# A change to a kernel

A Trainium2 kernel in raw Bass. Each change is traced through the code before it is run; then its result is given, and at the end why.

## The inputs

From the reference program:

~~~python
kernel_name = 'mk_decoder_postln_d1_seqx_r4_9ea57d'
~~~

The reference program's inputs, by name, type and shape:

~~~text
x: float32 [8, 256, 512]
ctx_2048: float32 [8, 256, 512]
mask_BxS2_ik0: int32 [8, 256]
L0_attn_W_Q: float32 [16, 512, 128]
L0_attn_W_K: float32 [16, 512, 128]
L0_attn_W_V: float32 [16, 512, 128]
L0_attn_W_O: float32 [16, 128, 512]
L0_attn_b_Q: float32 [16, 128]
L0_attn_b_K: float32 [16, 128]
L0_attn_b_V: float32 [16, 128]
L0_attn_b_O: float32 [512]
L0_xattn_Wq: float32 [512, 512]
L0_xattn_bq: float32 [512]
L0_xattn_Wk: float32 [512, 512]
L0_xattn_bk: float32 [512]
L0_xattn_Wv: float32 [512, 512]
L0_xattn_bv: float32 [512]
L0_xattn_Wo: float32 [512, 512]
L0_xattn_bo: float32 [512]
L0_xattn_ln_gamma: float32 [512]
L0_xattn_ln_beta: float32 [512]
L0_xattn_residual_scale: float32 []
L0_ffn_w1: float32 [2048, 512]
L0_ffn_b1: float32 [2048]
L0_ffn_gamma: float32 [2048]
L0_ffn_beta: float32 [2048]
L0_ffn_w2: float32 [512, 2048]
L0_ffn_b2: float32 [512]
~~~

## The kernel

This version passes the check below. Parts that the changes do not touch are left out, as marked.

~~~python
from contextlib import ExitStack
import concourse.bass as bass
from concourse import mybir
F32 = mybir.dt.float32
F32R = mybir.dt.float32r
BF16 = mybir.dt.bfloat16
I32 = mybir.dt.int32
ALU = mybir.AluOpType
ACT = mybir.ActivationFunctionType
AX_X = mybir.AxisListType.X
P = 128
def decoder_layer(nc, T, out):
    B, S, D = T["x"].shape
    HEADS = T["w_self"].shape[0] * 2
    GROUPS = HEADS // 2
    TILES = B * S // P
    PAIRS = B // 2
    CH = D // P
    UNITS = GROUPS * PAIRS * 2
    W = 2 * S
    LW = 3 * P
    SELF_SCALE = 1.0 / float(P) ** 0.5
# ... lines 23 to 29 stand in the diff
    ctx = ExitStack()
    with ctx:
        def sem(name):
            return ctx.enter_context(nc.semaphore(name))
        def keep(name, shape, dt=F32):
            return ctx.enter_context(nc.sbuf_tensor(name, shape, dt))
# ... lines 36 to 51 stand in the diff
        x2_ready = sem("x2_ready")
        x_maxed = sem("x_maxed")
        out_done = sem("out_done")
        shared_sems = {}
        ahead = {}
# ... lines 57 to 86 left out
def wait(eng, sem, value):
    if isinstance(value, int) and value <= 0:
        return
    eng.wait_ge(sem, value)
def self_attention(nc, T, env, keep):
# ... lines 92 to 100 stand in the diff
    psQ, psK, psV, psO, psS0, psS1, psT, psZ = bank
    psS = (psS0, psS1)
    with ExitStack() as ctx:
        def sem(name):
            return keep.enter_context(nc.semaphore(name))
        def sb(name, shape, dt=F32):
            return ctx.enter_context(nc.sbuf_tensor(name, shape, dt))
# ... lines 108 to 143 left out
        env["shared_sems"]["v_proj"] = v_proj
# ... lines 145 to 155 left out
        pT_ready = sem("pT_ready")
        z_mm = sem("z_mm")
        zh_ready = sem("zh_ready")
# ... lines 159 to 168 stand in the diff
            return not isinstance(t, int) or 0 <= t - lag < UNITS
# ... lines 170 to 176 stand in the diff
                emit(t, t % 8, None)
        def group(t, k, i, back=0):
            if i is None:
                return (t - back) // 8
            return i + (LAG + (k - LAG) % 8 - back) // 8
# ... lines 182 to 189 left out
        def sync(sp):
# ... lines 191 to 196 left out
            for dst, src, done in windows[:1] + stages[:2] + consts[:3] + stages[2:STG] + consts[3:] + windows[1:2]:
                sp.dma_start(dst, src).then_inc(done, 16)
            sp.dma_start(b1[:, 0, :], T["b1"].rearrange("(p k) -> p k", p=P)).then_inc(b1_in, 16)
            for n in range(STG, PIECES):
                sp.wait_ge(w_ready, n - STG + 1)
                dst, src, done = stages[n]
# ... lines 203 to 209 stand in the diff
            sp.wait_ge(b1_out, 16)
            for row, count in ((0, 3), (3, 2), (5, 1)):
# ... lines 212 to 221 stand in the diff
                for n, (ah, al, bh, bl) in enumerate(pairs):
                    pe.matmul(ps, ah, bh, start=n == 0, stop=False)
                    pe.matmul(ps, ah, bl, start=False, stop=False)
                    last = pe.matmul(ps, al, bh, start=False, stop=n == len(pairs) - 1)
                return last
# ... lines 227 to 238 left out
            def project_v(t, k):
# ... lines 240 to 243 left out
                for j in range(2):
# ... lines 245 to 247 left out
                    last = three(psV[:, j * 256:(j + 1) * 256],
# ... lines 249 to 259 left out
            def turn(u, b):
# ... lines 261 to 264 left out
                for n in range(3):
                    last = pe.transpose(psT[:, n * P:(n + 1) * P], p[:, b, n * P:(n + 1) * P], ident[:])
                last.then_inc(turned, 1)
            def mix(u, k, b):
                h, w = k % 2, k // 2
                pe.wait_ge(pT_ready, u * 2 + b + 1)
                if b == 0:
                    pe.wait_ge(v_ready, (u - h) + 2)
                    wait(pe, z_ready, u)
# ... lines 274 to 276 left out
                last = pe.matmul(psZ[:, o + P:o + S], v[:, w % 2, 2 * b + 1, h * P:(h + 1) * P],
# ... lines 278 to 283 stand in the diff
                    pe.wait_ge(z_ready, t - 2)
                    if w == 0:
                        pe.wait_ge(w_ready, (t - 4) + (O1 + 1))
                if isinstance(n, int) and n + j > 2 * UNITS - 8:
                    pe.wait_ge(qk_turned, 2 * UNITS)
# ... lines 289 to 295 left out
            def emit(t, k, i):
                odd = k % 2 == 1
                if live(t, 1):
                    score(t - 1, k - 1, 0)
                    score(t - 1, k - 1, 1)
                if live(t, 2):
                    turn(t - 2, 0)
                if live(t, 0):
                    project(t, k, 0)
                if live(t, 2):
                    turn(t - 2, 1)
                if odd and o_live(t, k):
                    output(t, k, 0)
                if live(t, 0):
                    project(t, k, 1)
                if odd and o_live(t, k):
                    output(t, k, 1)
                if live(t, 2):
                    mix(t - 2, (k - 2) % 8, 0)
                    mix(t - 2, (k - 2) % 8, 1)
                if not odd and o_live(t, k):
                    output(t, k, 0)
                if live(t, 0):
# ... lines 319 to 324 stand in the diff
                for c in range(CH):
                    dve.wait_ge(x_rounded, w * CH + c + 1)
                    tok = slice(w * W, (w + 1) * W)
                    nc.vector.tensor_tensor(x_lo[:, c, tok], acc[:, w * CH + c, :], x_hi[:, c, tok].bitcast(F32),
                                            ALU.subtract).then_inc(x_split, 1)
            def split_bias():
# ... lines 331 to 333 left out
                nc.vector.tensor_tensor(b1[:, 1, :], b1[:, 0, :], b1_parts[:, 0, :], ALU.subtract).then_inc(b1_split, 1)
                dve.wait_ge(b1_split, 2)
                nc.vector.tensor_copy(b1_parts[:, 1, :], b1[:, 1, :]).then_inc(b1_split, 1)
                dve.wait_ge(b1_split, 3)
# ... lines 338 to 348 stand in the diff
                nc.vector.scalar_tensor_tensor(s[:, b, :], psS[b][:, 0:LW], SELF_SCALE, tri[:],
                                               ALU.mult, ALU.mult).then_inc(s_ready, 1)
                dve.wait_ge(s_ready, u * 2 + b + 1)
                wait(dve, e_ready, (u - 1) * 2 + b + 1)
                nc.vector.tensor_reduce(neg_max[:, b, 0:1], s[:, b, 0:P], AX_X, ALU.max, negate=True,
                                        apply_absolute_value=True)
                nc.vector.tensor_reduce(neg_max[:, b, 1:2], s[:, b, P:LW], AX_X, ALU.max, negate=True,
                                        apply_absolute_value=True).then_inc(max_ready, 1)
            def rope(t, k, which, g2):
                ps = (psQ, psK)[which]
                dve.wait_ge(qk_proj, t * 2 + which + 1)
                wait(dve, qk_ready, (t - 1) * 2 + which + 1)
                bias = qk_bias[:, which, g2]
                for o, i, tab, dst in ((slice(0, P), slice(0, P), cos, rope_a),
# ... lines 363 to 365 left out
                    last = nc.vector.scalar_tensor_tensor(
# ... lines 367 to 396 left out
            def add_output(t, k, j):
                n, w, first = o_tiles(t, k)
                if isinstance(t, int) and t == 4 and j == 0:
                    dve.wait_ge(acc_in, 16)
                dve.wait_ge(o_mm, n + j + 1)
                wait(dve, o_added, n + j)
                tile = acc[:, 4 * w + first + j, :]
                nc.vector.tensor_tensor(tile, o_bank(n + j)[:, :], tile, ALU.add).then_inc(o_added, 1)
            def emit(t, k, i):
                odd = k % 2 == 1
                if live(t, 1):
                    mask_and_max(t - 1, 0)
                    mask_and_max(t - 1, 1)
                if live(t, 3):
                    z_low(t - 3, (k - 3) % 8)
                if live(t, 1):
                    v_out(t - 1, (k - 1) % 8, v_bias[:, bass.ds(group(t, k, i, 1) * 256, 256)])
                if odd and live(t, 5):
                    add_output(t - 1, (k - 1) % 8, 1)
                if live(t, 0):
                    rope(t, k, 0, bass.ds(group(t, k, i) * 2 + k % 2, 1))
                if odd and o_live(t, k):
                    add_output(t, k, 0)
                if live(t, 1):
                    times_sign(t - 1, 0)
                    times_sign(t - 1, 1)
                if live(t, 0):
                    rope(t, k, 1, bass.ds(group(t, k, i) * 2 + k % 2, 1))
                if live(t, 1):
                    invert(t - 1, 0)
                    invert(t - 1, 1)
                if odd and o_live(t, k):
                    add_output(t, k, 1)
                if not odd and o_live(t, k):
# ... lines 431 to 436 stand in the diff
                act.wait_ge(xT_in[w], 16)
                for c in range(CH):
                    nc.scalar.copy(x_hi[:, c, w * W:(w + 1) * W], acc[:, w * CH + c, :]).then_inc(x_rounded, 1)
            def abs_and_sign(u, b):
                act.wait_ge(s_ready, u * 2 + b + 1)
                wait(act, p_ready, (u - 1) * 2 + b + 1)
# ... lines 443 to 461 left out
            def z_high(u, k):
                h, w = k % 2, k // 2
                act.wait_ge(z_mm, u + 1)
                if h == 0:
                    wait(act, o_mm, (u - 4) * 2 + 4)
                nc.scalar.copy(z_hi[:, w % 2, h, :], psZ[:, :]).then_inc(zh_ready, 1)
# ... lines 468 to 473 stand in the diff
                    for n in (Q0, K0):
# ... lines 475 to 492 left out
            def emit(t, k, i):
                if i is not None:
                    next_pieces(t, k, i)
                if live(t, 3):
                    z_high(t - 3, (k - 3) % 8)
                if live(t, 1):
                    abs_and_sign(t - 1, 0)
                if live(t, 2):
                    take_turned(t - 2, 0)
                if live(t, 1):
                    exps(t - 1, 0)
                    abs_and_sign(t - 1, 1)
                    exps(t - 1, 1)
                if live(t, 2):
                    take_turned(t - 2, 1)
                if live(t, 1):
                    totals(t - 1, 0)
# ... lines 510 to 516 stand in the diff
                nc.gpsimd.tensor_tensor(w_lo[:, n, :], stage[:, n % STG, :], w_hi[:, n, :].bitcast(F32),
                                        ALU.subtract).then_inc(w_ready, 1)
            def add_rope(t, k, which):
                pool.wait_ge(qk_turned, t * 2 + which + 1)
                wait(pool, scores, (t - 2) * 2 + 2)
                nc.gpsimd.tensor_tensor(qk[:, k % 2, which, :], rope_a[:, which, :], rope_b[:, which, :],
                                        ALU.add).then_inc(qk_ready, 1)
            def norm(u, b):
                pool.wait_ge(inv_ready, u * 2 + b + 1)
                for rows, cols in ((0, slice(0, P)), (1, slice(P, LW))):
                    n = cols.stop - cols.start
                    last = nc.gpsimd.tensor_tensor(p[:, b, cols], p[:, b, cols],
# ... lines 529 to 540 left out
            def emit(t, k, i):
                if i is not None:
                    next_pieces(t, k)
                if isinstance(t, int) and t == 0:
                    split_low(Q1, 0)
                    add_rope(t, k, 0)
                    split_low(K1, 0)
                    add_rope(t, k, 1)
                    split_low(O0, 0)
                    split_low(O1, 0)
                elif live(t, 0):
                    add_rope(t, k, 0)
                    add_rope(t, k, 1)
                if live(t, 1):
                    norm(t - 1, 0)
                    norm(t - 1, 1)
# ... lines 557 to 560 left out
def cross_attention(nc, T, env, keep):
    (acc, ident, bank, o_added, x2_ready, B, CH, D, S, TILES, CROSS_SCALE, LN_EPS, UNITS) = (env[n] for n in (
        "acc ident bank o_added x2_ready B CH D S TILES CROSS_SCALE LN_EPS UNITS").split())
    xmax, x_maxed = env["xmax"], env["x_maxed"]
    K_, V_, Q_, O_ = 0, 4, 8, 12
    PIECES, STG = 16, 4
    HEADS_IN = 4
    H = P // HEADS_IN
# ... lines 569 to 571 left out
    v_proj = env["shared_sems"]["v_proj"]
    with ExitStack() as ctx:
        def sem(name):
            return keep.enter_context(nc.semaphore(name))
        def sb(name, shape, dt=F32):
            return ctx.enter_context(nc.sbuf_tensor(name, shape, dt))
# ... lines 578 to 603 left out
        ones = sb("ones", [P, H])
        gamma = sb("gamma", [P, D])
        beta = sb("beta", [P, D])
# ... lines 607 to 618 left out
        small_in = sem("xsmall_in")
# ... lines 620 to 631 left out
        kq_out = sem("kq_out")
# ... lines 633 to 644 left out
        o_mm = sem("xo_mm")
# ... lines 646 to 660 left out
        env["shared_sems"].update(kq_mm=kq_mm, kq_out=kq_out, x1_kept=x1_kept, c_ready=c_ready, xw_ready=w_ready,
                                  wo_ready=wo_ready, xo_mm=o_mm)
        ahead = env["ahead"]
# ... lines 664 to 697 left out
        def tensor(pe):
# ... lines 699 to 790 left out
            def emit(b, par):
                for i in range(CH):
                    if live(b):
                        score(b, par, i)
                    if i == 2 and live(b + 1):
                        turn_x(b + 1, 0)
                        turn_x(b + 1, 1)
                    pb, pc = before(b, i)
                    if live(pb):
                        mix(pb, par if i else 1 - par, pc)
                    if i in (1, 2) and live(b, 1):
# ... lines 802 to 809 stand in the diff
        def vector(dve):
            dve.wait_ge(o_added, ATTEND_DONE)
            dve.wait_ge(small_in, SMALL)
            nc.vector.memset(ones[:], 1.0)
# ... lines 814 to 913 left out
            def x2_max(b):
                for j in range(2):
                    dve.wait_ge(x2_ready, b * 2 + j + 1)
                    nc.vector.tensor_reduce(xmax[:, bass.ds(b * 2 + j, 1)], acc[:, tile_at(b, j), :], AX_X, ALU.max,
                                            apply_absolute_value=True).then_inc(x_maxed, 1)
            def emit(b, par):
                for i in range(CH):
                    if live(b):
                        clip(b, i)
                    if i == 2 and live(b + 1):
                        take_x(b + 1, 0)
# ... lines 925 to 932 stand in the diff
                            nc.vector.tensor_tensor(w_lo[:, n, :], stage[:, n % STG, :],
                                                    w_hi[:, n, :].bitcast(F32), ALU.subtract).then_inc(wo_ready, 1)
# ... lines 935 to 960 left out
        def scalar(act):
# ... lines 962 to 1005 left out
            def emit(b, par):
                for i in range(CH):
                    if live(b):
                        exps(b, par, i, (0, 1))
                    nb, npar = b + 1, 1 - par
                    if i == 2 and live(nb):
                        round_x(nb, 0)
                        round_x(nb, 1)
                    if i < 2 and live(nb):
                        take_k(nb, npar, 2 * i)
                    if live(b):
                        exps(b, par, i, (2, 3))
                    if i == 3 and live(nb):
                        take_q(nb, npar, 1)
                    pb, pc = before(b, i)
                    if live(pb):
                        round_o(pb, par if i else 1 - par, pc)
                    if live(nb):
                        if i < 2:
                            take_k(nb, npar, 2 * i + 1)
                        elif i == 2:
                            take_q(nb, npar, 0)
                            keep_x(nb, 0)
                            keep_x(nb, 1)
                        else:
                            for o in (2, 3):
                                take_q(nb, npar, o)
                    if i == 3 and live(b + 2):
                        if not (isinstance(b, int) and b + 2 == 0):
                            round_c(b + 2)
# ... lines 1036 to 1043 stand in the diff
                pool.wait_ge(w_rounded, n + 1)
                nc.gpsimd.tensor_tensor(w_lo[:, n, :], stage[:, n % STG, :], w_hi[:, n, :].bitcast(F32),
                                        ALU.subtract).then_inc(w_ready, 1)
            def split_c(b):
                pool.wait_ge(c_rounded, b + 1)
                nc.gpsimd.tensor_tensor(c_lo[:], c_raw[:], c_hi[:].bitcast(F32), ALU.subtract).then_inc(c_ready, 1)
# ... lines 1050 to 1087 left out
            def emit(b, par):
                for i in range(CH):
                    if i == 3 and live(b, 2):
                        root(2, b - 2, (x2_ready, (b - 2) * 2))
                    if live(b):
                        sum_e(b, i)
                    pb, pc = before(b, i)
                    if live(pb):
                        split_o(pb, par if i else 1 - par, pc)
                    if i == 0 and live(b, 2):
                        finish_y(b - 2, par)
                    if i == 1 and live(b + 1):
                        root(0, b + 1, (x1_ready, (b + 1) * 2))
                    if i == 2:
                        if live(b + 2):
                            if not (isinstance(b, int) and b + 2 == 0):
                                add_bias(b + 2)
                        if live(b, 1):
                            root(1, b - 1, (scaled, b - 1))
                    if i == 3:
                        if live(b + 2):
                            if not (isinstance(b, int) and b + 2 == 0):
                                split_c(b + 2)
            bodies(pool, emit)
# ... lines 1112 to 1151 stand in the diff
        xr = sb("xr", [P, 3, TILES])
        gsum = sb("gsum", [P, 2, 2])
# ... lines 1154 to 1161 left out
        ystats = sb("ystats", [P, 2, 6])
        ymv = sb("ymv", [P, 2, 2])
# ... lines 1164 to 1176 stand in the diff
            return 0 <= t < TILES
        def load_weights(sp):
            sems = env["shared_sems"]
            sp.wait_ge(sems["kq_mm"], B * 8)
            sp.wait_ge(sems["c_ready"], B)
# ... lines 1182 to 1212 stand in the diff
                n = 5 * (t - 1) + 4
                if live(t - 3):
                    pe.wait_ge(s["hT_ready"], (t - 3) * 4 + 2)
                for c in range(CH):
                    last = pe.transpose(psT[n % 3][:, c * P:(c + 1) * P], xs[:, t % 2, c * P:(c + 1) * P], ident[:])
                last.then_inc(s["x_turned"], 1)
            def up(t, f):
# ... lines 1220 to 1226 stand in the diff
                if f % 2 == 0 and t > 0:
                    pe.wait_ge(s["gelu_ready"], (t - 1) * 2 + f // 2 + 1)
                cols = slice(f * 512, (f + 1) * 512)
                for c in range(CH):
                    pe.matmul(psH[f], xT[:, t % 2, c, :], w1[:, c, cols], start=c == 0, stop=False)
                pe.matmul(psH[f], rT[:, t, :], bias_rows[:, cols], start=False, stop=True).then_inc(s["f1"], 1)
            def turn_h(t, g):
# ... lines 1234 to 1244 left out
                for c in range(4):
                    k = 4 * g + c
                    last = pe.transpose(psT[n % 3][:, c * P:(c + 1) * P], hn[:, t % 3, k * P:(k + 1) * P], ident[:])
# ... lines 1248 to 1254 stand in the diff
                    if k % 4 == 0:
                        pe.wait_ge(s["hT_ready"], t * 4 + k // 4 + 1)
                    last = pe.matmul(psO, hT[:, t % 2, k, :], w2[:, k, :], start=k == 0, stop=k == FCH - 1)
                last.then_inc(s["f2"], 1)
            pe.wait_ge(s["fconsts"], 1)
# ... lines 1260 to 1262 left out
            for t in range(-1, TILES + 2):
# ... lines 1264 to 1268 left out
                if live(t + 1):
# ... lines 1270 to 1351 stand in the diff
            dve.wait_ge(s["x_guarded"], 1)
            nc.vector.reciprocal(xsc[:], xg[:]).then_inc(s["x_scaled"], 1)
            nc.vector.tensor_scalar(xd[:], xg[:], w_mean[:, 0:1], None, ALU.mult).then_inc(s["x_guarded"], 1)
            dve.wait_ge(s["x_guarded"], 2)
            nc.vector.reciprocal(xr[:, 0, :], xd[:]).then_inc(s["r_set"], 1)
# ... lines 1357 to 1360 left out
            nc.vector.tensor_tensor(xr[:, 1, :], xr[:, 0, :], recips[:, :, 0], ALU.subtract).then_inc(s["r_set"], 1)
# ... lines 1362 to 1365 left out
            nc.vector.tensor_tensor(xr[:, 2, :], xr[:, 1, :], recips[:, :, 3], ALU.subtract).then_inc(s["r_set"], 1)
            dve.wait_ge(s["r_set"], 3)
            nc.vector.tensor_copy(recips[:, :, 5], xr[:, 2, :]).then_inc(s["r_split"], 1)
            def mean(t):
# ... lines 1370 to 1373 left out
                nc.vector.tensor_scalar(nm[:, p:p + 1], gsum[:, p, 0:1], gsum[:, p, 1:2], -1.0 / F, ALU.add, ALU.mult
                                        ).then_inc(s["mean_ready"], 1)
            def scale_gamma(t):
# ... lines 1377 to 1383 stand in the diff
                nc.vector.scalar_tensor_tensor(hn[:, t % 3, :], h[:, p, :], nm[:, p:p + 1], gamma[:], ALU.add, ALU.mult
# ... lines 1385 to 1429 left out
            for t in range(-1, TILES + 3):
# ... lines 1431 to 1438 left out
                if live(t + 1):
# ... lines 1440 to 1453 stand in the diff
                if t > 1:
                    act.wait_ge(s["u_ready"], t - 1)
                p = t % 2
                nc.scalar.activation(h[:, p, half * 1024:(half + 1) * 1024], psum[:, half * 1024:(half + 1) * 1024],
                                     ACT.Gelu, scale=xd[:, t:t + 1], accum_out=gsum[:, p, half:half + 1]
# ... lines 1459 to 1471 left out
            def take_h(t, g):
# ... lines 1473 to 1476 left out
                nc.scalar.activation(hT[:, t % 2, 4 * g:4 * g + 4, :].rearrange("p c n -> p (c n)"), psT[n % 3],
                                     ACT.Identity, bias=nrnd[:]).then_inc(s["hT_ready"], 1)
# ... lines 1479 to 1486 stand in the diff
                if live(t):
# ... lines 1488 to 1554 left out
def kernel(**inputs):
# ... lines 1556 to 1560 left out
    B, S, D = x.shape
    H, _, E = a["L0_attn_W_Q"].shape
    C = D // P
# ... lines 1564 to 1582 left out
    arrays = {
# ... lines 1584 to 1586 left out
        "qk_bias": np.stack([a["L0_attn_b_Q"][:, even_odd].T, a["L0_attn_b_K"][:, even_odd].T], axis=1),
        "v_bias": a["L0_attn_b_V"].reshape(-1),
        "cos": np.concatenate([cos, cos]),
# ... lines 1590 to 1597 stand in the diff
        "ctxT": a["ctx_2048"].reshape(B, S, C, P).transpose(0, 3, 2, 1),
        "mask": a["mask_BxS2_ik0"].reshape(B * S // P, P).T,
        "xq_bias": a["L0_xattn_bq"].reshape(C, P).T, "xk_bias": a["L0_xattn_bk"].reshape(C, P).T,
# ... lines 1601 to 1605 left out
    feeds, T = {}, {}
    for name, value in arrays.items():
        value = np.ascontiguousarray(value)
        feeds[name + "_dram"] = value
        T[name] = nc.dram_tensor(name + "_dram", value.shape, mybir.dt.from_np(value.dtype), kind="ExternalInput").ap()
# ... lines 1611 to 1615 left out
~~~

## The check

Each version is built for the chip and then run in the instruction-level simulator with its race detector on. The run must end, and the outputs must be finite and agree with the reference within bounds. A version can fail by a data race, a semaphore race, a deadlock, NaN or inf, wrong values, a read of memory that it has not written, or a refusal by the build. The simulator fills memory that was never written with NaN and refuses most reads of bytes that still belong to an earlier tile.

## Change 1, to the kernel above

~~~diff
--- before.py
+++ after.py
@@ -23,7 +23,8 @@
     XH = 16
     XD = D // XH
     CROSS_SCALE = 1.0 / float(XD) ** 0.5
-    F = T["w1"].shape[2]
+    F = T["gamma1"].shape[0]
+    W_PIECES, W_COLS = T["w_ffn"].shape[0], T["w_ffn"].shape[2]
     FCH = F // P
     LN_EPS = 1e-5
     ROUND = 1.5 * 2.0 ** 23
@@ -36,16 +37,18 @@
         acc = keep("acc", [P, TILES, D])
         ident = keep("ident", [P, P])
         ones = keep("fones", [P, P])
-        w_part = keep("w_part", [P, 2, 4])
+        w_part = keep("w_part", [P, W_PIECES])
         w_sum = keep("w_sum", [P, 2])
         w_mean = keep("w_mean", [P, 2])
         w_inv = keep("w_inv", [P, 2])
         rnd = keep("rnd", [P, 1])
+        nrnd = keep("nrnd", [P, 1])
+        w_signs = nc.dram_tensor("w_signs", [W_PIECES, P, W_COLS], BF16, kind="Internal").ap()
         psum = ctx.enter_context(nc.psum_tensor("psum", [P, 8 * 512], F32))
         bank = [psum[:, i * 512:(i + 1) * 512] for i in range(8)]
         xmax = keep("xmax", [P, TILES])
-        recips = keep("recips", [P, TILES, P], BF16)
-        bias_rows = keep("bias_rows", [P, F], BF16)
+        recips = keep("recips", [P, TILES, 6], BF16)
+        bias_rows = keep("bias_rows", [6, F], BF16)
         const_in = sem("const_in")
         acc_in = sem("acc_in")
         o_added = sem("o_added")
@@ -92,9 +95,13 @@
     (acc, ident, bank, const_in, acc_in, o_added, UNITS, CH, D, W, S, LW, PAIRS, GROUPS, TILES,
      SELF_SCALE) = (env[n] for n in (
          "acc ident bank const_in acc_in o_added UNITS CH D W S LW PAIRS GROUPS TILES SELF_SCALE").split())
-    F, recips, bias_rows = (env[n] for n in "F recips bias_rows".split())
+    (F, recips, bias_rows, W_PIECES, W_COLS, w_part, w_sum, w_mean, w_inv, ones, rnd, nrnd, w_signs, ROUND) = (
+        env[n] for n in ("F recips bias_rows W_PIECES W_COLS w_part w_sum w_mean w_inv ones rnd nrnd w_signs "
+                         "ROUND").split())
     LAG = 5
     PIECES = 8
+    W_EPS = 1e-5
+    SCALED_IN = 4
     Q0, K0, V0, V1, Q1, K1, O0, O1 = range(8)
     QP, KP, OP = (Q0, Q1), (K0, K1), (O0, O1)
     STG = 4
@@ -159,10 +166,21 @@
         z_ready = sem("z_ready")
         o_mm = sem("o_mm")
         b1_in = sem("b1_in")
-        rows_clear = sem("rows_clear")
         b1_out = sem("b1_out")
         env["shared_sems"]["rows_in"] = rows_in = sem("rows_in")
         b1_split = sem("b1_split")
+        w_raw = sb("w_raw", [P, 2, W_COLS])
+        w_sign = sb("w_sign", [P, W_COLS], BF16)
+        raw_in = [sem(f"raw_in{i}") for i in range(2)]
+        w_consts = sem("w_consts")
+        w_totalled = sem("w_totalled")
+        w_folded = sem("w_folded")
+        w_meant = sem("w_meant")
+        w_meaned = sem("w_meaned")
+        w_inverted = sem("w_inverted")
+        w_shifted = sem("w_shifted")
+        w_signed = sem("w_signed")
+        env["shared_sems"]["w_kept"] = w_kept = sem("w_kept")
         b1 = sb("b1", [P, 3, F // P])
         b1_parts = sb("b1_parts", [P, 3, F // P], BF16)
         def live(t, lag):
@@ -170,7 +188,12 @@
         def slots(eng, emit):
             for t in range(LAG):
                 emit(t, t % 8, None)
-            with eng.Fori(0, GROUPS - 1) as i:
+            with eng.Fori(0, SCALED_IN) as i:
+                for j in range(LAG, LAG + 8):
+                    emit(i * 8 + j, j % 8, i)
+            for j in range(LAG, LAG + 8):
+                emit(SCALED_IN * 8 + j, j % 8, SCALED_IN)
+            with eng.Fori(SCALED_IN + 1, GROUPS - 1) as i:
                 for j in range(LAG, LAG + 8):
                     emit(i * 8 + j, j % 8, i)
             for t in range(UNITS - 8 + LAG, UNITS + LAG):
@@ -203,7 +226,6 @@
                 sp.dma_start(dst, src).then_inc(done, 16)
             for dst, src, done in windows[2:]:
                 sp.dma_start(dst, src).then_inc(done, 16)
-            sp.wait_ge(rows_clear, 1)
             sp.wait_ge(b1_split, 5)
             pieces = nc.dram_tensor("b1_pieces", [3, F], BF16, kind="Internal").ap()
             sp.dma_start(pieces.rearrange("c (p k) -> p c k", p=P), b1_parts[:]).then_inc(b1_out, 16)
@@ -212,10 +234,40 @@
                 sp.dma_start(bias_rows[row:row + count, :], pieces[0:count, :]).then_inc(rows_in, 16)
             sp.wait_ge(x_split, TILES)
             sp.dma_start(acc[:], T["x"].rearrange("b (j p) d -> p (b j) d", p=P)).then_inc(acc_in, 16)
-            with sp.Fori(1, GROUPS) as g:
-                for n in range(PIECES):
+            def load_group(g, pieces):
+                for n in pieces:
                     sp.wait_ge(w_ready, g * PIECES + (n - STG + 1))
                     sp.dma_start(stage[:, n % STG, :], T["w_self"][g, n]).then_inc(stage_in[n % STG], 16)
+            def load_raw(q, buf):
+                sp.dma_start(w_raw[:, buf, :], T["w_ffn"][q]).then_inc(raw_in[buf], 16)
+            def keep_signs(q):
+                sp.wait_ge(w_signed, q + 1)
+                sp.dma_start(w_signs[q], w_sign[:]).then_inc(w_kept, 16)
+            load_raw(0, 0)
+            load_raw(1, 1)
+            for g in range(1, GROUPS):
+                load_group(g, range(4))
+                if g - 1 > SCALED_IN:
+                    for r in range(2):
+                        q = (g - 2 - SCALED_IN) * 6 + r + 2
+                        keep_signs(q)
+                        load_raw(q + 2, r)
+                load_group(g, range(4, PIECES))
+                if g - 1 < SCALED_IN:
+                    for q in range(4 * g - 4, 4 * g):
+                        sp.wait_ge(w_totalled, q + 1)
+                        load_raw((q + 2) % W_PIECES, q % 2)
+                elif g - 1 == SCALED_IN:
+                    for q in range(2):
+                        keep_signs(q)
+                        load_raw(q + 2, q % 2)
+                else:
+                    for r in range(2, 6):
+                        q = (g - 2 - SCALED_IN) * 6 + r + 2
+                        keep_signs(q)
+                        load_raw(q + 2, q % 2)
+            for q in range(W_PIECES - 2, W_PIECES):
+                keep_signs(q)
         def tensor(pe):
             def three(ps, pairs):
                 last = None
@@ -278,6 +330,10 @@
                                  pT[:, b, S:LW], start=False, stop=True)
                 if b == 1:
                     last.then_inc(z_mm, 1)
+            def total_weights():
+                pe.wait_ge(w_folded, 2)
+                pe.wait_ge(w_consts, 1)
+                pe.matmul(psT[:, LW:LW + 2], ones[:], w_sum[:], start=True, stop=True).then_inc(w_meant, 1)
             def output(t, k, j):
                 n, w, first = o_tiles(t, k)
                 if j == 0 and first == 0:
@@ -319,6 +375,8 @@
                     project_v(t, k)
                 if not odd and o_live(t, k):
                     output(t, k, 1)
+                if isinstance(t, int) and i == SCALED_IN and k == 7:
+                    total_weights()
             slots(pe, emit)
         def vector(dve):
             def split_x(w):
@@ -338,11 +396,24 @@
                 nc.vector.tensor_tensor(b1[:, 2, :], b1[:, 1, :], b1_parts[:, 1, :], ALU.subtract).then_inc(b1_split, 1)
                 dve.wait_ge(b1_split, 4)
                 nc.vector.tensor_copy(b1_parts[:, 2, :], b1[:, 2, :]).then_inc(b1_split, 1)
-            nc.vector.memset(recips[:], 0.0)
-            nc.vector.memset(bias_rows[:], 0.0).then_inc(rows_clear, 1)
+            nc.vector.memset(ones[:], 1.0)
+            nc.vector.memset(rnd[:], ROUND)
+            nc.vector.memset(nrnd[:], -ROUND).then_inc(w_consts, 1)
             split_x(0)
             split_bias()
             dve.wait_ge(const_in, 96)
+            def fold_weights():
+                dve.wait_ge(w_totalled, W_PIECES)
+                half = W_PIECES // 2
+                for n in range(2):
+                    nc.vector.tensor_reduce(w_sum[:, n:n + 1], w_part[:, n * half:(n + 1) * half], AX_X, ALU.add
+                                            ).then_inc(w_folded, 1)
+            def scale_weights():
+                dve.wait_ge(w_meant, 1)
+                nc.vector.tensor_scalar(w_mean[:], psT[:, LW:LW + 2], 1.0 / (W_PIECES // 2 * W_COLS * P), W_EPS,
+                                        ALU.mult, ALU.max).then_inc(w_meaned, 1)
+                dve.wait_ge(w_meaned, 1)
+                nc.vector.reciprocal(w_inv[:], w_mean[:]).then_inc(w_inverted, 1)
             def mask_and_max(u, b):
                 dve.wait_ge(scores, u * 2 + b + 1)
                 wait(dve, abs_ready, (u - 1) * 2 + b + 1)
@@ -431,6 +502,10 @@
                     add_output(t, k, 0)
                 if isinstance(t, int) and t < PAIRS - 1:
                     split_x(t + 1)
+                if isinstance(t, int) and i == SCALED_IN and k == 6:
+                    fold_weights()
+                if isinstance(t, int) and i == SCALED_IN and k == 0:
+                    scale_weights()
             slots(dve, emit)
         def scalar(act):
             def round_x(w):
@@ -468,6 +543,34 @@
             def round_piece(g, n):
                 act.wait_ge(stage_in[n % STG], g * (PIECES // STG * 16) + (n // STG + 1) * 16)
                 nc.scalar.copy(w_hi[:, n, :], stage[:, n % STG, :]).then_inc(w_rounded, 1)
+            def total_piece(q):
+                act.wait_ge(raw_in[q % 2], (q // 2 + 1) * 16)
+                nc.scalar.activation(w_sign[:], w_raw[:, q % 2, :], ACT.Abs, accum_out=w_part[:, q:q + 1]
+                                     ).then_inc(w_totalled, 1)
+            def sign_piece(q):
+                if q == 0:
+                    act.wait_ge(w_consts, 1)
+                    act.wait_ge(w_inverted, 1)
+                act.wait_ge(raw_in[q % 2], (W_PIECES // 2 + q // 2 + 1) * 16)
+                of = q // (W_PIECES // 2)
+                raw = w_raw[:, q % 2, :]
+                nc.scalar.activation(raw, raw, ACT.Identity, scale=w_inv[:, of:of + 1], bias=rnd[:]
+                                     ).then_inc(w_shifted, 1)
+                act.wait_ge(w_shifted, q + 1)
+                wait(act, w_kept, q * 16)
+                nc.scalar.activation(w_sign[:], raw, ACT.Sign, bias=nrnd[:]).then_inc(w_signed, 1)
+            def ffn_pieces(t, k, i):
+                if i is None:
+                    if t in (UNITS - 3, UNITS - 2):
+                        sign_piece(W_PIECES - 2 + t - (UNITS - 3))
+                elif i < SCALED_IN:
+                    if k in (6, 1, 2, 3):
+                        total_piece(i * 4 + (6, 1, 2, 3).index(k))
+                elif i == SCALED_IN:
+                    if k in (2, 3):
+                        sign_piece(k - 2)
+                elif k in (5, 6, 1, 2, 3, 4):
+                    sign_piece((i - SCALED_IN - 1) * 6 + 2 + (5, 6, 1, 2, 3, 4).index(k))
             def next_pieces(t, k, i):
                 if k == 7:
                     act.wait_ge(qk_proj, (t - 1) * 2 + 2)
@@ -510,7 +613,9 @@
                     totals(t - 1, 1)
                 if isinstance(t, int) and t + 2 < PAIRS:
                     round_x(t + 2)
-            slots(act, emit)
+                ffn_pieces(t, k, i)
+            for t in range(UNITS + LAG):
+                emit(t, t % 8, (t - LAG) // 8 if LAG <= t < UNITS - 8 + LAG else None)
         def gpsimd(pool):
             def split_low(n, g_done):
                 pool.wait_ge(w_rounded, g_done + (n + 1))
@@ -802,8 +907,6 @@
                         output(b - 1, 1 - par, i - 1)
                     if live(b + 1):
                         PARTS[i](b + 1)
-                    if isinstance(b, int):
-                        ahead["tensor"](pe, b, i)
             bodies(pe, emit)
         def tile_at(b, j):
             return b * 2 + j
@@ -925,8 +1028,6 @@
                         take_x(b + 1, 1)
                     if i == 3 and live(b + 1):
                         take_mask(b + 1, 1 - par)
-                    if isinstance(b, int):
-                        ahead["vector"](dve, b, i)
                     if isinstance(b, int) and b == -1 and i == 2:
                         for n in range(O_, PIECES):
                             dve.wait_ge(w_rounded, n + 1)
@@ -1036,8 +1137,6 @@
                     if isinstance(b, int) and b == -1 and i < 2:
                         for n in range((Q_, O_)[i], (Q_, O_)[i] + 4):
                             round_piece(n)
-                    if isinstance(b, int):
-                        ahead["scalar"](act, b, i)
             bodies(act, emit)
         def gpsimd(pool):
             def split_low(n):
@@ -1112,40 +1211,32 @@
         return {"sync": sync, "tensor": tensor, "vector": vector, "scalar": scalar, "gpsimd": gpsimd}
 def feed_forward(nc, T, out, env, keep):
     (acc, ident, bank, psum, x2_ready, out_done, B, CH, D, F, FCH, TILES, LN_EPS, ROUND, ones, w_part, w_sum, w_mean,
-     w_inv, rnd, xmax, recips, bias_rows) = (env[n] for n in (
+     w_inv, rnd, nrnd, w_signs, xmax, recips, bias_rows) = (env[n] for n in (
          "acc ident bank psum x2_ready out_done B CH D F FCH TILES LN_EPS ROUND ones w_part w_sum w_mean w_inv rnd "
-         "xmax recips bias_rows").split())
-    QUARTER = D * F // P // 4
+         "nrnd w_signs xmax recips bias_rows").split())
     QMAX = 127.0
     EPS = 1e-5
     psH, psT, psO = bank[0:4], bank[4:7], bank[7]
-    psW = (bank[5], bank[0])
     with ExitStack() as ctx:
         def sem(name):
             return keep.enter_context(nc.semaphore(name))
         def sb(name, shape, dt=F32):
             return ctx.enter_context(nc.sbuf_tensor(name, shape, dt))
-        raw1 = sb("raw1", [P, 3, QUARTER])
+        w1 = sb("w1", [P, CH, F], BF16)
+        gamma = sb("gamma1", [P, F])
         spare = sb("fspare", [P, F])
-        raw2 = sb("raw2", [P, 3, QUARTER])
-        gamma = sb("gamma1", [P, F])
-        raw_last = sb("raw_last", [P, 2, QUARTER])
-        w_raw = [[raw1[:, 0, :], raw1[:, 1, :], raw1[:, 2, :], raw_last[:, 0, :]],
-                 [raw2[:, 0, :], raw2[:, 1, :], raw2[:, 2, :], raw_last[:, 1, :]]]
-        w1 = sb("w1", [P, CH, F], BF16)
         w2 = sb("w2", [P, FCH, D], BF16)
         beta = sb("beta1", [P, F])
+        xs = sb("xs", [P, 2, D])
+        yb = sb("yb", [P, 2, D])
+        hn = sb("hn", [P, 3, F])
         b2 = sb("b2", [P, D])
         h = sb("h", [P, 2, F])
-        hn = raw1
         hT = sb("hT", [P, 2, FCH, P], BF16)
-        xs = sb("xs", [P, 2, D])
         xT = sb("xT", [P, 2, CH, P], BF16)
-        rT = sb("rT", [P, TILES, P], BF16)
+        rT = sb("rT", [6, TILES, P], BF16)
         ident_b = sb("ident_b", [P, P], BF16)
-        yb = sb("yb", [P, 2, D])
         m_half = sb("fm_half", [P, 1])
-        nrnd = sb("nrnd", [P, 1])
         xg = sb("xg", [P, TILES])
         xsc = sb("xsc", [P, TILES])
         xd = sb("xd", [P, TILES])
@@ -1164,13 +1255,12 @@
         yv = sb("yv", [P, 2])
         yr = sb("yr", [P, 2])
         ym = sb("ym", [P, 2])
-        names = ("w_totals w2_totals w_folded w_meant w_meaned w_inverted w_shifted w_cut w_quantised w2_quantised "
-                 "fconsts x_guarded x_scaled r_set r_split r_turned rT_ready xs_ready x_turned xT_ready f1 "
+        names = ("fconsts x_guarded x_scaled r_set r_split r_turned rT_ready xs_ready x_turned xT_ready f1 "
                  "gelu_ready mean_ready u_ready squared vared rooted hn_ready h_maxed h_guarded h_scaled d2_ready "
                  "rounded h_turned hT_ready f2 acc_biased y_ready y_stat y_aggr y_guarded y_rooted y_centred "
                  "y_normed").split()
         s = {n: sem("f_" + n) for n in names}
-        w_in = [[sem(f"w{n + 1}_in{c}") for c in range(4)] for n in range(2)]
+        w_in = [sem(f"w{n + 1}_in") for n in range(2)]
         small_in = {n: sem(n + "_in") for n in ("gamma1", "beta1", "b2")}
         out_done2 = [out_done, sem("out_done1")]
         def live(t):
@@ -1182,31 +1272,24 @@
             sp.wait_ge(sems["x1_kept"], TILES)
             sp.wait_ge(sems["xw_ready"], 12)
             sp.wait_ge(sems["wo_ready"], CH)
-            for n, name in enumerate(("w1", "w2")):
-                whole = T[name].rearrange("p a b -> p (a b)")
-                for c in range(4):
-                    sp.dma_start(w_raw[n][c], whole[:, c * QUARTER:(c + 1) * QUARTER]).then_inc(w_in[n][c], 16)
-            sp.wait_ge(sems["xo_mm"], TILES)
-            sp.dma_start(gamma[:], T["gamma1"].partition_broadcast(P)).then_inc(small_in["gamma1"], 16)
+            half = w_signs.shape[0] // 2
+            sp.wait_ge(sems["w_kept"], w_signs.shape[0] * 16)
+            for n, w in enumerate((w1, w2)):
+                sp.dma_start(w[:].rearrange("p a b -> p (a b)").rearrange("p (n k) -> p n k", n=half),
+                             w_signs[n * half:(n + 1) * half].rearrange("n p k -> p n k")).then_inc(w_in[n], 16)
+            for dst, src in ((gamma, "gamma1"), (beta, "beta1"), (b2, "b2")):
+                sp.dma_start(dst[:], T[src].partition_broadcast(P)).then_inc(small_in[src], 16)
         def sync(sp):
-            sp.wait_ge(x2_ready, TILES)
-            for dst, src in ((beta, "beta1"), (b2, "b2")):
-                sp.dma_start(dst[:], T[src].partition_broadcast(P)).then_inc(small_in[src], 16)
             for t in range(TILES):
                 sp.wait_ge(s["y_normed"], t + 1)
                 sp.dma_start(T["out"][t], yb[:, t % 2, :]).then_inc(out_done2[t % 2], 16)
             for done in out_done2:
                 sp.wait_ge(done, TILES // 2 * 16)
-        def total_weight(pe, n):
-            if n == 0:
-                pe.wait_ge(env["shared_sems"]["kq_out"], B * 8)
-            pe.wait_ge(s["w_folded"], n + 1)
-            pe.matmul(psW[n][:, 0:1], ones[:], w_sum[:, n:n + 1], start=True, stop=True).then_inc(s["w_meant"], 1)
         def tensor(pe):
             def turn_recips(j):
                 ps = psH[j].bitcast(BF16)
                 for i in range(4):
-                    last = pe.transpose(ps[:, i * P:(i + 1) * P], recips[:, 4 * j + i, :], ident_b[:])
+                    last = pe.transpose(ps[0:6, i * P:(i + 1) * P], recips[:, 4 * j + i, :], ident_b[:])
                 last.then_inc(s["r_turned"], 1)
             def turn_x(t):
                 pe.wait_ge(s["xs_ready"], t + 1)
@@ -1220,7 +1303,7 @@
                 if f == 0:
                     pe.wait_ge(s["xT_ready"], t + 1)
                     if t == 0:
-                        pe.wait_ge(s["w_quantised"], 1)
+                        pe.wait_ge(w_in[0], 16)
                 if t == 0:
                     pe.wait_ge(s["rT_ready"], 4)
                     pe.wait_ge(env["shared_sems"]["rows_in"], 3 * 16)
@@ -1248,7 +1331,7 @@
                 last.then_inc(s["h_turned"], 1)
             def down(t):
                 if t == 0:
-                    pe.wait_ge(s["w2_quantised"], 4)
+                    pe.wait_ge(w_in[1], 16)
                 if t > 0:
                     pe.wait_ge(s["y_ready"], t)
                 for k in range(FCH):
@@ -1270,82 +1353,10 @@
                     turn_x(t + 1)
                 if live(t - 2):
                     down(t - 2)
-        def abs_sum(dve, n, c):
-            dve.wait_ge(w_in[n][c], 16)
-            nc.vector.tensor_reduce(w_part[:, n, c:c + 1], w_raw[n][c], AX_X, ALU.add, apply_absolute_value=True
-                                    ).then_inc(s["w_totals"], 1)
-        def fold(dve, n):
-            dve.wait_ge(s[("w_totals", "w2_totals")[n]], 4)
-            nc.vector.tensor_reduce(w_sum[:, n:n + 1], w_part[:, n, :], AX_X, ALU.add).then_inc(s["w_folded"], 1)
-        def weight_scale(dve, n):
-            col = slice(n, n + 1)
-            dve.wait_ge(s["w_meant"], n + 1)
-            nc.vector.tensor_scalar(w_mean[:, col], psW[n][:, 0:1], 1.0 / (D * F), EPS, ALU.mult, ALU.max
-                                    ).then_inc(s["w_meaned"], 1)
-            dve.wait_ge(s["w_meaned"], n + 1)
-            nc.vector.reciprocal(w_inv[:, col], w_mean[:, col]).then_inc(s["w_inverted"], 1)
-        def cut_weight(dve, n, c):
-            flat = (w1, w2)[n][:].rearrange("p a b -> p (a b)")
-            dve.wait_ge(s["w_shifted"], n * 4 + c + 1)
-            nc.vector.tensor_scalar(flat[:, c * QUARTER:(c + 1) * QUARTER], w_raw[n][c], ROUND, 1.0,
-                                    ALU.subtract, ALU.min).then_inc(s["w_cut"], 1)
-        def floor_weight(dve, n):
-            flat = (w1, w2)[n][:].rearrange("p a b -> p (a b)")
-            dve.wait_ge(s["w_cut"], n * 4 + 4)
-            nc.vector.tensor_scalar(flat, flat, -1.0, None, ALU.max).then_inc(s["w_quantised"], 1)
-        def abs_sum_2(act, c):
-            act.wait_ge(w_in[1][c], 16)
-            flat = w1[:].rearrange("p a b -> p (a b)")
-            nc.scalar.activation(flat[:, c * QUARTER:(c + 1) * QUARTER], w_raw[1][c], ACT.Abs,
-                                 accum_out=w_part[:, 1, c:c + 1]).then_inc(s["w2_totals"], 1)
-        def shift_weight(act, n):
-            act.wait_ge(s["w_inverted"], n + 1)
-            for c in range(4):
-                nc.scalar.activation(w_raw[n][c], w_raw[n][c], ACT.Identity, scale=w_inv[:, n:n + 1], bias=rnd[:]
-                                     ).then_inc(s["w_shifted"], 1)
-        def vector_ahead(dve, b, i):
-            if (b, i) == (B - 1, 1):
-                nc.vector.memset(ones[:], 1.0)
-                nc.vector.memset(rnd[:], ROUND)
-                abs_sum(dve, 0, 0)
-                abs_sum(dve, 0, 1)
-            elif (b, i) == (B - 1, 2):
-                abs_sum(dve, 0, 2)
-            elif (b, i) == (B, 1):
-                abs_sum(dve, 0, 3)
-                fold(dve, 0)
-            elif (b, i) == (B, 2):
-                fold(dve, 1)
-            elif (b, i) == (B, 3):
-                weight_scale(dve, 0)
-                weight_scale(dve, 1)
-            elif (b, i) == (B + 1, 1):
-                cut_weight(dve, 0, 0)
-                cut_weight(dve, 0, 1)
-            elif (b, i) == (B + 1, 3):
-                cut_weight(dve, 0, 2)
-                cut_weight(dve, 0, 3)
-                floor_weight(dve, 0)
-        def tensor_ahead(pe, b, i):
-            if (b, i) == (B, 2):
-                total_weight(pe, 0)
-            elif (b, i) == (B, 3):
-                total_weight(pe, 1)
-        def scalar_ahead(act, b, i):
-            if (b, i) == (B - 1, 3):
-                abs_sum_2(act, 0)
-                abs_sum_2(act, 1)
-            elif (b, i) == (B, 0):
-                abs_sum_2(act, 2)
-                abs_sum_2(act, 3)
-            elif (b, i) == (B, 3):
-                shift_weight(act, 0)
-                shift_weight(act, 1)
-        env["ahead"].update(sync=load_weights, tensor=tensor_ahead, vector=vector_ahead, scalar=scalar_ahead)
+        env["ahead"].update(sync=load_weights)
         def vector(dve):
             dve.wait_ge(x2_ready, TILES)
             nc.vector.memset(m_half[:], -0.5)
-            nc.vector.memset(nrnd[:], -ROUND)
             nc.vector.tensor_copy(ident_b[:], ident[:]).then_inc(s["fconsts"], 1)
             dve.wait_ge(env["x_maxed"], TILES)
             nc.vector.tensor_scalar(xg[:], xmax[:], EPS, 1.0 / QMAX, ALU.max, ALU.mult).then_inc(s["x_guarded"], 1)
@@ -1377,7 +1388,6 @@
                 dve.wait_ge(s["mean_ready"], t + 1)
                 if t == 0:
                     dve.wait_ge(small_in["gamma1"], 16)
-                    dve.wait_ge(s["w_quantised"], 1)
                 if t > 2:
                     dve.wait_ge(s["h_turned"], (t - 3) * 4 + 4)
                 p = t % 2
@@ -1440,14 +1450,9 @@
                     take_x(t + 1)
         def scalar(act):
             act.wait_ge(x2_ready, TILES)
-            def sign_weight(c):
-                flat = w2[:].rearrange("p a b -> p (a b)")
-                act.wait_ge(s["w_shifted"], 4 + c + 1)
-                nc.scalar.activation(flat[:, c * QUARTER:(c + 1) * QUARTER], w_raw[1][c], ACT.Sign, bias=nrnd[:]
-                                     ).then_inc(s["w2_quantised"], 1)
             def take_recips(j):
                 act.wait_ge(s["r_turned"], j + 1)
-                nc.scalar.copy(rT[:, 4 * j:4 * j + 4, :].rearrange("p t n -> p (t n)"), psH[j].bitcast(BF16)[:, 0:4 * P]
+                nc.scalar.copy(rT[:, 4 * j:4 * j + 4, :].rearrange("p t n -> p (t n)"), psH[j].bitcast(BF16)[0:6, 0:4 * P]
                                ).then_inc(s["rT_ready"], 1)
             def gelu(t, half):
                 act.wait_ge(s["f1"], t * 4 + half * 2 + 2)
@@ -1479,8 +1484,6 @@
             act.wait_ge(s["fconsts"], 1)
             for j in range(4):
                 take_recips(j)
-            for c in range(4):
-                sign_weight(c)
             for t in range(0, TILES + 2):
                 if live(t - 2):
                     take_h(t - 2, 0)
@@ -1590,8 +1593,9 @@
         "sin": np.concatenate([sin, -sin]),
         "tri": np.concatenate([lower, np.ones((P, P), np.float32), lower], axis=1),
         "ident": np.eye(P, dtype=np.float32),
-        "w1": a["L0_ffn_w1"].T.reshape(C, P, -1).transpose(1, 0, 2),
-        "w2": a["L0_ffn_w2"].T.reshape(-1, P, D).transpose(1, 0, 2),
+        "w_ffn": np.stack([a["L0_ffn_w1"].T.reshape(C, P, -1).transpose(1, 0, 2).reshape(P, 8, -1),
+                           a["L0_ffn_w2"].T.reshape(-1, P, D).transpose(1, 0, 2).reshape(P, 8, -1)]
+                          ).transpose(0, 2, 1, 3).reshape(16, P, -1),
         "b1": a["L0_ffn_b1"], "gamma1": a["L0_ffn_gamma"], "beta1": a["L0_ffn_beta"], "b2": a["L0_ffn_b2"],
         "b_o": a["L0_attn_b_O"],
         "w_cross": w_cross,
~~~

### Trace

1. The diff in order.
- Shapes: `F` from `gamma1`; new `W_PIECES`, `W_COLS`.
- Kept buffers: `w_part` [P,16], `nrnd`, DRAM `w_signs`; `recips` [P,TILES,6]; `bias_rows` [6,F].
- Self-attention: `w_raw`, `w_sign`, ten semaphore names plus `raw_in[2]`; `rows_clear` goes.
- `slots`: Fori 0..3, Python i=4, Fori 5..; ACT fully unrolled.
- SP: raw loads and sign stores woven into group loads.
- PE: `total_weights` into `psT[:, LW:LW+2]`. DVE: constants, fold, scale. ACT: `total_piece`, `sign_piece`.
- Cross: the `ahead` hooks for PE, DVE and ACT go.
- FFN: new SBUF order, weights loaded from `w_signs`, `rT` on 6 partitions, old quantisation removed.
- Host: `w_ffn`.

2. Sizes. `hn = raw1` with use `hn[:, t % 3, :]` gives QUARTER = F. QUARTER = D·F/512, so D=512 and CH=4. Eight units per group give PAIRS=4, B=8, TILES=16, S=256. The host fixes W_PIECES=16; the old `QUARTER` of F, with halved pieces, gives W_COLS = F/2. The sign schedule covers i=4 (pieces 0,1), six pieces per later i, and 14,15 in the tail. Sixteen pieces therefore need i=5,6 and GROUPS=8, UNITS=64. The SP formulas use the same numbers: g=7 ends at q=(7-6)*6+5+2=13 and the final loop keeps 14 and 15.

3. Loop split. Each i runs k=5,6,7,0,1,2,3,4. The PE/DVE/Pool middle body has integer t=37..44. Do integer-only branches fire there? `t == 4`, `t < PAIRS - 1`, `t == 0` and `n + j > 2 * UNITS - 8` are false. In the Foris t is not an integer, so the `i == SCALED_IN` tests short-circuit. ACT gets i=(t-5)//8 for t=5..60, the same numbering. t=61 and 62 give pieces 14 and 15, once each.

4. Raw buffer counts. First pass: piece q waits `(q // 2 + 1) * 16` on its parity. The next load of that buffer follows `sp.wait_ge(w_totalled, q + 1)`, so one transfer per semaphore is in flight. At g=4, q=14 and 15 load `(q + 2) % 16` = 0 and 1. Each parity has 128 by then; `sign_piece(0)` waits (8+0+1)*16=144. Piece 15 waits 256, the total of 16 loads. The DMA rule of the Trainium skill, one semaphore per in-flight slot, is respected.

5. Sign stores share `w_kept`. Can two be in flight? DMA q+1 needs `w_signed` q+2, and ACT reaches that only after `wait(act, w_kept, (q+1) * 16)`. So one at a time, and overwriting `w_sign` waits for its store. In-place shift then Sign is separated by `act.wait_ge(w_shifted, q + 1)`. The reload of the raw buffer follows `w_signed`.

6. Deadlock on SP. At g=6 the stores of pieces 2 and 3 precede loading weight pieces 4..7. Those signs run at i=5, k=5 and 6, ahead of the k=7 `next_pieces` branch. Piece 6 is signed at k=3 and needs `load_raw(6)`, which follows `load_group(6, 4..7)`, gated on `w_ready` up to 52, the V1 split. The V1 rounding position is in lines 475 to 492, left out; the printed k=7 entry with Q0,K0 shows pieces starting early in the slot. No printed cycle. At g=7, pieces 8,9 go at k=5,6 and 12,13 at k=3,4, likewise.

7. Totals. Last total at t=35; fold at t=38 waits 16; PE total at t=39 waits `w_folded` 2 and `w_consts` 1; DVE scale at t=40; ACT sign 0 at t=42 waits `w_inverted`. Every wait points to earlier work. The divisor 8·W_COLS·128 equals D·F, as before. `ones`, `rnd`, `nrnd` are memset under those names; the third memset carries the semaphore on a strict FIFO engine.

8. PSUM bank 6. Total at the end of PE t=39: `mix(37, 1)` has already waited `pT_ready` 76, so the earlier reads of psT are over if, as the name says, `take_turned` raises it (its body is left out). The columns 384:386 are outside the transposes' 0:384, so the sums survive. The DVE read at t=40 comes after `rope(40, 1)`, which waits `qk_proj` 82. PE issues that projection after `turn(38, 1)`, and matmuls complete in order, so the turns of 38 are finished. ACT's read of them precedes `totals(39, ...)`; that `invert` waits for the totals is in omitted lines.

9. Later neighbour: `turn(39, 0)` at PE t=41 writes the same bank. It needs `norm(39, 0)`, hence `inv_ready` from DVE t=40, raised before `scale_weights`. Is the scale read ordered before it? No printed line gives that edge. Bytes are disjoint; only the bank is shared, and the Trainium skill's PSUM page asks for guarding by bank. In time, `norm(39, 0)` follows two Pool adds and two of its own, and PE still has its second output and two scores to issue. DVE has one small inversion, one add and the two-column read. A real overlap looks unlikely, but this is an open risk.

10. FFN overlay, in KiB from the phase's base. Old: raw1 0–24, spare 24–32, raw2 32–56, gamma 56–64, raw_last 64–80, w1 80–96. New: w1 0–16, gamma 16–24, spare 24–32, w2 32–48, beta 48–56, xs/yb 56–64, hn 64–88, b2 88–90. Early writes of w1, gamma, w2 and beta fall inside old raw1 and raw2, which were loaded behind the same waits. Dropping the `xo_mm` wait suits, because 56–64 now holds only xs and yb, late buffers. `b2` lands in old w1 space, formerly written by ACT at (B,0). Who holds it in cross-attention is in lines 578 to 603, left out; open.

11. `w_sign` belongs to the self-attention stack and the last store is not waited for there. What later covers its address is left out too. `load_weights` waits 256 before reading DRAM.

12. Bias rows: DMAs cover rows 0–2, 3–4 and 5, all six, so the removed memset leaves no gap. The recips columns shown are 0, 3 and 5 by read or write; the other copies are in omitted lines. The transpose [128,6] gives [6,128], written to `ps[0:6, ...]` and copied to the 6-partition `rT`. The matmul contracts over 6 on both sides.

13. Values. Sign of the rounded quotient is -1, 0 or 1, the same as rounding and clipping; bf16 holds it exactly. The host transpose gives [16,128,W_COLS], and the `p n k` load rebuilds the flat order. `w_mean` is written long before its FFN reads. PE waits for `w_in[0]` and `w_in[1]`, and gamma for its own semaphore. Removed semaphores have no printed waiter left.

14. Space: self-attention gains 10·(F/2048) KiB and kept `recips` returns about 4 KiB; the total cannot be formed.

15. Weighing: counts, schedule and values close. The riskiest new access is the DVE read of `psT[:, LW:LW+2]`, held behind earlier turns by `rope(40, 1)`'s `qk_proj` wait, with only a same-bank, disjoint-column question left after it. The forecast is a pass; the likeliest failure is a race at that bank or in the overlays.

Verdict before the run: it passes the check (chance of passing: 60 in 100).

### Result

The version failed with a data race.

~~~text
PsumBankConflict: PSUM bank conflict (core 0): PE WRITE(psum) and the earlier DVE READ(psum) both use PSUM bank 6, partitions 0-31, and nothing orders them: the earlier instruction is DVE instruction #904 and engine PE is only synchronized with DVE instructions through #903.
Prior Instruction I-7528 : DVE TensorScalarPtr wait:S[w_meant]>=1 out=[dt.float32@w_mean_set:[[2, 128], [1, 2]]] in=[dt.float32@psum_set+3456:[[4096, 128], [1, 2]], 0.00000095367431640625, 0.00001] op0=AluOpType.mult reverse0=False op1=AluOpType.max reverse1=False apply_transpose=False is_tensor_scalar_addr=False is_scalar_tensor_tensor=False is_tensor_tensor_scan=False negate_second_output=False  update:S[w_meaned]++1
Current Instruction I-1951 :  PE Matmult wait:S[pT_ready]>=78 out=[dt.float32@psum_set+3072:[[4096, 128], [1, 128]]] in=[dt.float32@ident_set:[[128, 128], [1, 128]], dt.float32@p_set:[[768, 128], [1, 128]]] start_tensor_calc=True stop_tensor_calc=True is_transpose=True tile_size=(128, 128) tile_position=(0, 0) 
~~~

## Trying a fix

Step 9 found this fault: DVE #904, waiting for `w_meant`, is the bank 6 read in `scale_weights`. The PE write with `pT_ready>=78` is `turn(39, 0)` at t=41. PE, synchronized only through #903, needs to wait for that read's own increment, `w_meaned`.

~~~diff
--- before.py
+++ after.py
@@ -356,4 +356,6 @@
                     score(t - 1, k - 1, 1)
                 if live(t, 2):
+                    if isinstance(t, int) and i == SCALED_IN and k == 1:
+                        pe.wait_ge(w_meaned, 1)
                     turn(t - 2, 0)
                 if live(t, 0):
~~~

The wait comes once, at t=41, before the first bank 6 write after the scale read, and `w_meaned` rises when that read completes. DVE reaches the read at the end of t=40 and needs only earlier PE work there, so no cycle arises. No semaphore or buffer is added. The remaining risk is a hidden fault in the sign schedule or the unprinted overlays, which this run had not reached; a pass is more likely. Chance of passing: 83 in 100.

The patched version passed the check.

The run confirms the edge: the patched version passes, though it was not run on a chip. The patch cures the fault. `w_meaned` is raised by the reading instruction, and the one wait precedes `turn(39, 0)`, the next PE write of that bank. It gives up only the overlap of that read with the turn and the PE work queued behind it; no part of the change is lost.

## Why change 1 failed

The deciding rule is the PSUM page's in the Trainium skill: two engines' accesses to one bank and quadrant must be ordered, even at different addresses. Before the change DVE did not read `psT` in the printed lines of self-attention, and the weight totals lay in `psW`, banks 5 and 0, in a later phase. For reuse of the bank, the message shows the turn waiting for `pT_ready`; that edge does not order the new DVE read, and the other waits of `turn` are left out.

A chip could be harmed. The PSUM page measured a TensorE write against a VectorE access in one bank and quadrant, disjoint columns included: error 1004 and wrong reads, with no arbitration. It needs overlap in time; whether this timing gives it is not run.

The trace in hindsight. Step 9 named the exact pair, bank and missing edge, then set it aside: "A real overlap looks unlikely, but this is an open risk." It weighed durations, although the check runs a race detector and asks for an ordering. Its own sentence "No printed line gives that edge", with `scale_weights()` printed after the last `add_output` in `emit`, was reason enough to forecast a race, though the waits of `turn` are left out.

Step 15 rightly kept the same-bank question open, but still forecast a pass. The `qk_proj` wait in `rope(40, 1)` orders the read after earlier turns and does nothing for the next turn.

Step 1 miscounted: beside `raw_in` the diff adds nine semaphores in self-attention, from `w_consts` to `w_kept`, not ten. The slot numbers recount correctly: total at 39, scale at 40, turn at 41.

The overlays left open in steps 10 and 11 are untouched by the repair and stand in the patched version, which passed the simulator.

To carry over. When a small result borrows spare columns of a PSUM bank in use, find what orders its read after the earlier accesses and before the later accesses, reads and writes alike, that other engines make to the same bank and quadrant. Neither disjoint columns nor likely timing replaces that ordering.
